# A change to a kernel

A Trainium2 kernel in raw Bass. Each change is traced through the code before it is run; then its result is given, and at the end why.

## The inputs

From the reference program:

~~~python
kernel_name = 'mk_lm_tower_d1_tok_ids2048_r4_fe0bb3'
~~~

The reference program's inputs, by name, type and shape:

~~~text
x: int32 [2, 1024]
L0_tok_hot_token_ids: int32 [8000]
L0_tok_hot_emb_w: float32 [8000, 512]
L0_tok_cold_emb_w: float32 [24000, 128]
L0_tok_proj_w: float32 [512, 128]
L0_attn_w_project: float32 [1536, 512]
L0_attn_w_out: float32 [512, 512]
L0_ffn_Wr: float32 [16, 512]
L0_ffn_bias: float32 [16]
L0_ffn_Wg: float32 [16, 512, 256]
L0_ffn_Wu: float32 [16, 512, 256]
L0_ffn_Wd: float32 [16, 256, 512]
L0_ffn_sWg: float32 [512, 256]
L0_ffn_sWu: float32 [512, 256]
L0_ffn_sWd: float32 [256, 512]
~~~

## The kernel

This version passes the check below. Parts that the changes do not touch are left out, as marked.

~~~python
from contextlib import ExitStack
import concourse.bass as bass
from concourse import mybir
F32 = mybir.dt.float32
F32R = mybir.dt.float32r
BF16 = mybir.dt.bfloat16
I32 = mybir.dt.int32
U32 = mybir.dt.uint32
ALU = mybir.AluOpType
ACT = mybir.ActivationFunctionType
AX = mybir.AxisListType
P = 128
VOCAB, NUM_HOT, NUM_COLD = 32000, 8000, 24000
BATCH, SEQ, D = 2, 1024, 512
T = BATCH * SEQ
NT = T // P
KC = D // P
LATENT = 128
HEADS, HD = 16, 32
GROUPS, GH = HEADS // 4, 4
ATT_SCALE = float(HD) ** -0.5
QT = SEQ // P
LN_EPS = 1e-5
E, TOPK, FF = 16, 2, 256
W_EPS = 1e-9
HI = VOCAB // 256
HOT_P, HOT_C = 125, 64
SKIP = 100000.0
TILES = TOPK * T // P + E - 1
WRING = 4
LAG = 4
SPLIT0 = 5
SLOT_RING = 6
# ... lines 34 to 40 stand in the diff
        self.eng, self.sem, self.n = eng, sem, start
    def __call__(self, ins):
        ins.then_inc(self.sem, 1)
        self.n = self.n + 1
        self.eng.wait_ge(self.sem, self.n)
def build(nc, a, out):
    ctx = ExitStack()
    with ctx:
        def sb(name, shape, dt=F32, where=ctx):
            return where.enter_context(nc.sbuf_tensor(name, shape, dt))
        def sem(name):
            return ctx.enter_context(nc.semaphore(name))
        ident = sb("ident", [P, P])
        ident_bf = sb("ident_bf", [P, P], BF16)
        tri_bf = sb("tri_bf", [P, P], BF16)
        ones_bf = sb("ones_bf", [P, P], BF16)
        mask_bf = sb("mask_bf", [P, P], BF16)
        iota_bf = sb("iota_bf", [P, 256], BF16)
        half_neg = sb("half_neg", [P, 1])
        iota_e = sb("iota_e", [P, E])
        iota_p128 = sb("iota_p128", [P, T // P])
        iota_j = sb("iota_j", [P, TILES])
        iota_f = sb("iota_f", [P, P])
        tok_no1 = sb("tok_no1", [P, NT])
        upto_e = sb("upto_e", [P, E, E])
        psum = ctx.enter_context(nc.psum_tensor("psum", [P, 8, 512], F32))
        def bank(i, n=1):
            return psum[:, i:i + n, :].rearrange("p a n -> p (a n)")
        xn2_dram = nc.dram_tensor("xn2_scratch", [T, D], F32, kind="Internal").ap()
        h_dram = nc.dram_tensor("h_scratch", [T, D], F32, kind="Internal").ap()
        xnT = sb("xnT", [P, KC, T])
# ... lines 72 to 106 left out
        projT = tk("projT", [LATENT, D])
        hot_all = tk("hot_all", [P, NT, D])
# ... lines 109 to 112 left out
        stats = tk("stats", [P, 2, 6])
        mv = tk("mv", [P, 2, 2])
        rstd = tk("rstd", [P, 2])
        xn = tk("xn", [P, 2, D])
        tok_ctx.close()
        attnT = sb("attnT", [P, GROUPS * T])
        att_ctx = ExitStack()
        ak = lambda name, shape, dt=F32: sb(name, shape, dt, att_ctx)
        w_unit = ak("w_unit", [P, KC, 3 * P])
        full = ak("full", [P, 2, 512])
        part_hi = ak("part_hi", [P, 2, SEQ], F32R)
        part_lo = ak("part_lo", [P, 2, SEQ], F32R)
        q_stack, k_stack, v_unit = [], [], []
        for b in range(BATCH):
            v_unit.append(ak(f"v_unit{b}", [P, QT, P]))
            q_stack.append(ak(f"q_stack{b}", [P, GH, SEQ], F32R))
            k_stack.append(ak(f"k_stack{b}", [P, GH, SEQ], F32R))
        nmax = ak("nmax", [P, 4])
        probs = [ak(f"probs{i}", [P, SEQ]) for i in range(PSLOTS)]
        probsT = [ak("probsT0", [P, GH, SEQ - P]), ak("probsT1", [P, GH, SEQ])]
        z_sum = ak("z_sum", [P, 2, GH])
        z_rec = ak("z_rec", [P, 2, GH])
        z_inv = ak("z_inv", [P, 2, GH, HD])
        z_rows = ak("z_rows", [P, 2, P])
        att_ctx.close()
        acc = sb("acc", [P, NT, D])
        op_ctx = ExitStack()
        wo_hi = sb("wo_hi", [P, KC, D], F32R, op_ctx)
        wo_lo = sb("wo_lo", [P, KC, D], F32R, op_ctx)
        at_hi = sb("at_hi", [P, 2, D], F32R, op_ctx)
# ... lines 143 to 154 stand in the diff
        wr = sb("wr", [P, KC, E])
        bias = sb("bias", [P, E])
        xn2 = sb("xn2", [P, 2, D])
        stats2 = sb("stats2", [P, 2, 6])
        mv2 = sb("mv2", [P, 2, 2])
        rstd2 = sb("rstd2", [P, 2])
        ws_hi = sb("ws_hi", [P, KC + 2, D], F32R)
        ws_lo = sb("ws_lo", [P, KC + 2, D], F32R)
        w_dn = sb("w_dn", [P, WRING, 2, D])
        ws_full = w_dn[:, :, :, :].rearrange("p s k n -> p (s k) n")
        xs_hi = sb("xs_hi", [P, 2, D], F32R)
        xs_lo = sb("xs_lo", [P, 2, D], F32R)
        gs_hi = sb("gs_hi", [P, 2, FF], F32R)
        gs_lo = sb("gs_lo", [P, 2, FF], F32R)
        logits = sb("logits", [P, NT, E])
        row_red = sb("row_red", [P, NT])
        probs_e = sb("probs_e", [P, NT, E])
        top_v = sb("top_v", [P, NT, 8])
        top_i = sb("top_i", [P, NT, 8], U32)
        top_f = sb("top_f", [P, NT, TOPK])
        w_sum = sb("w_sum", [P, NT])
        w_top = sb("w_top", [P, NT, TOPK])
        oh_e = sb("oh_e", [P, TOPK, NT, E])
        oh_any = sb("oh_any", [P, NT, E], BF16)
        count_e = sb("count_e", [P, E])
        tiles_e = sb("tiles_e", [P, E])
        tiles_to = sb("tiles_to", [P, E])
        tiles_to_i = sb("tiles_to_i", [P, E], I32)
        base_e = sb("base_e", [P, E])
        pos_all = sb("pos_all", [P, NT, E])
        pos_pick = sb("pos_pick", [P, NT, E])
# ... lines 186 to 189 left out
        tile_e = sb("tile_e", [P, TILES])
        tile_e_i = sb("tile_e_i", [P, TILES], I32)
        slot_hi = sb("slot_hi", [P, SLOT_RING, 2, TILES])
        slot_f = sb("slot_f", [P, TILES])
        slot_tok = sb("slot_tok", [P, TILES], I32)
        slot_w = sb("slot_w", [P, TILES])
        slot_pad = sb("slot_pad", [P, TILES])
        slot_out = sb("slot_out", [P, TILES], I32)
# ... lines 198 to 205 left out
        s_athi = sem("attention_tile_high_ready")
        s_atlo = sem("attention_tile_low_ready")
        s_rtw = sem("router_weights_loaded")
        s_hl = [sem(f"h_loaded{i}") for i in range(NT)]
        s_sw = sem("shared_weights_loaded")
        s_wshi = sem("shared_weights_high_ready")
        s_wslo = sem("shared_weights_low_ready")
        s_xshi = sem("shared_rows_high_ready")
        s_xslo = sem("shared_rows_low_ready")
        s_gshi = sem("shared_gated_high_ready")
        s_op = sem("output_projected")
        s_acc = sem("residual_ready")
        s_var2 = sem("variance2_ready")
        s_rstd2 = sem("rstd2_ready")
        s_xn2 = sem("xn2_ready")
        s_xst = [sem(f"xn2_stored{i}") for i in range(2)]
        s_x2T = sem("xn2_turned")
        s_x2C = sem("xn2T_ready")
        s_lg = sem("logits_summed")
        s_lgc = sem("logits_copied")
        s_shift = sem("logits_shifted")
        s_exp = sem("router_exp_ready")
        s_oh = sem("choices_ready")
        s_rank = sem("ranks_summed")
        s_slot = sem("slot_onehots_ready")
        s_slotm = sem("slot_matmuls_done")
        s_plan = sem("plan_ready")
        s_gu = sem("gate_up_ready")
        s_silu = sem("silu_ready")
        s_gated = sem("gated_ready")
        s_gT = sem("gated_turned")
# ... lines 237 to 243 stand in the diff
        s_wr = sem("expert_weights_ready")
        s_yadd = sem("y_added")
        s_pad = sem("spare_rows_stored")
        s_out = sem("out_stored")
        s_w = sem("unit_weights_loaded")
        s_fill = sem("projection_ready")
        s_fact = sem("projection_copied_by_act")
        s_fdve = sem("projection_copied_by_dve")
        s_hi = sem("high_parts_ready")
        s_lo = sem("low_parts_ready")
        s_stack = [sem(f"stacks_loaded{b}") for b in range(BATCH)]
        s_S = sem("scores_ready")
        s_M = sem("row_max_ready")
        s_E = sem("probs_ready")
        s_T = sem("probs_turned")
        s_Ca = sem("probsT_copied_by_act")
        s_Cd = sem("probsT_copied_by_dve")
        s_Zr = sem("z_reciprocal_ready")
        s_Z = sem("z_inverse_ready")
        s_PV = sem("heads_summed")
        s_ZR = sem("z_rows_ready")
        s_AT = sem("attnT_ready")
        s_in = sem("ids_loaded")
        s_proj = sem("projT_loaded")
        s_const = sem("constants_ready")
        s_pool = sem("pool_step")
        s_dve = sem("dve_step")
        s_act = sem("act_step")
        s_ohhi = sem("hot_onehot_hi_ready")
        s_ohlo = sem("hot_onehot_lo_ready")
        s_row = sem("hot_row_part_ready")
        s_chunk = sem("even_chunk_part_ready")
        s_chunk_act = sem("odd_chunk_part_ready")
        s_table = sem("table_summed")
        s_seen = sem("seen_counted")
        s_zero = sem("gather_buffers_zeroed")
        s_zeros = sem("zero_row_ready")
        s_base = sem("base_summed")
        s_tab = sem("tables_ready")
        s_toh = sem("token_onehot_ready")
        s_tohT = sem("token_onehot_turned")
        s_tohC = sem("token_onehot_copied")
# ... lines 286 to 292 stand in the diff
        s_cvec = sem("cold_projected")
        s_h = sem("h_ready")
        s_hst = sem("h_stored")
        s_var = sem("variance_ready")
        s_rstd = sem("rstd_ready")
        s_xn = sem("xn_ready")
        s_xT = sem("xn_turned")
        s_xC = sem("xnT_ready")
        block = ctx.enter_context(nc.Block())
        BATCHES = 4
        PER = NT // BATCHES
        HEAD = 16
        STACKED = 16 * 8 * GH
        STEPS = QT * GH
        FILLS = 6
        def turned_banks(i):
            return 1 if i < 4 else 2
        def copier(i, h, k):
            return "dve" if k else "act"
        banks = [(i, h, k) for i in range(QT) for h in range(GH) for k in range(turned_banks(i))]
        UB = len(banks)
        UCOPY = {e: sum(copier(*x) == e for x in banks) for e in ("act", "dve")}
        def bank_no(i, h, k):
            return banks.index((i, h, k))
        def copies(e, upto):
            return sum(copier(*x) == e for x in banks[:upto])
        def wait_bank_free(pe, u, n):
            m = n - 2
            x = banks[m % UB]
            v = u if m >= 0 else u - 1
            e = copier(*x)
            pe.wait_ge(s_Ca if e == "act" else s_Cd, HEAD + v * UCOPY[e] + copies(e, m % UB + 1))
        def load_w(sp, g):
            sp.dma_start(w_unit[:, :, :], a["wqkv"][g] if isinstance(g, int) else
                         a["wqkv"][bass.ds(g, 1), :, :, :].rearrange("o p k n -> (o p) k n")).then_inc(s_w, 16)
        def stack(sp, u, b, sides=(0, 1), first=False):
            if not first:
                sp.wait_ge(s_S, HEAD + (u - 1) * STEPS)
            for side in sides:
                st = (q_stack, k_stack)[side][b]
                sp.wait_ge(s_lo, HEAD + 4 * u + 2 * side + 2)
                for r in range(4):
                    low = r % 2 if side == 0 else r // 2
                    src = part_lo if low else part_hi
                    for h in range(GH):
                        sp.dma_start(st[32 * r:32 * r + 32, h, :].bitcast(F32),
                                     src[32 * h:32 * h + 32, side, :].bitcast(F32)).then_inc(s_stack[b], 16)
        def att_sp(sp):
# ... lines 341 to 346 left out
            with sp.Fori(0, GROUPS - 1) as g:
# ... lines 348 to 351 left out
        def split_part(pool, u, b, side, half, loaded):
            c = slice(half * 512, half * 512 + 512)
            pool.wait_ge(s_fact if side == 0 else s_fdve, HEAD + 3 * u + half + 1)
            if loaded is not None:
                pool.wait_ge(s_stack[1 - b], loaded)
            passed(pool)
            pool.tensor_copy(part_hi[:, side, c], full[:, side, :]).then_inc(s_hi, 1)
            pool.wait_ge(s_hi, HEAD + 4 * u + 2 * side + half + 1)
            pool.tensor_tensor(part_lo[:, side, c], full[:, side, :],
                               part_hi[:, side, c].bitcast(F32), ALU.subtract).then_inc(s_lo, 1)
        def att_pool(pool):
            def split(u, b, loaded):
                for side in range(2):
                    for half in range(2):
                        split_part(pool, u, b, side, half, loaded)
# ... lines 367 to 370 left out
            with pool.Fori(0, GROUPS - 1) as g:
                group(g, False)
            group(GROUPS - 1, True)
        def fill_evac(eng, who, u, f, b):
            src = bank(7)
            n = HEAD + FILLS * u + f + 1
            if f in (0, 1) and who == "act":
                eng.wait_ge(s_fill, n)
                eng.wait_ge(s_lo, HEAD + 4 * u + (f if f else -2))
                eng.activation(full[:, 0, :], src, ACT.Copy, scale=-ATT_SCALE).then_inc(s_fact, 1)
# ... lines 381 to 392 left out
        def fill_piece(pe, u, b, f, k, loads):
# ... lines 394 to 397 left out
            if f < 4:
                side, half = f // 2, f % 2
                t0 = b * SEQ + half * 512
                mm = pe.matmul(bank(7), w_unit[:, k, side * P:(side + 1) * P], xnT[:, k, t0:t0 + 512],
                               start=(k == 0), stop=(k == KC - 1), skip_group_check=True)
            else:
                t0 = b * SEQ + ((f - 4) * 4 + k) * P
                for c in range(KC):
                    mm = pe.matmul(bank(7)[:, k * P:(k + 1) * P], xnT[:, c, t0:t0 + P],
                                   w_unit[:, c, 2 * P:3 * P], start=(c == 0), stop=(c == KC - 1))
            if k == KC - 1:
                mm.then_inc(s_fill, 1)
        def att_pe(pe):
            def scores(u, b, n):
# ... lines 412 to 415 left out
                for c0 in range(0, (i + 1) * P, 512):
                    c1 = min(max((i + 1) * P, c0 + 256), c0 + 512)
                    own = c0 <= i * P < c1
                    mm = pe.matmul(dst[:, c0:c1], qs, k_stack[b][:, h, c0:c1], start=True, stop=not own)
                    if own:
                        mm = pe.matmul(dst[:, i * P:(i + 1) * P], ident_bf[:, :], mask_bf[:, :], start=False,
                                       stop=True)
                mm.then_inc(s_S, 1)
            def turn(u, n):
                i, h = n // GH, n % GH
                pe.wait_ge(s_E, HEAD + u * STEPS + n + 1)
                for k in range(turned_banks(i)):
                    m = bank_no(i, h, k)
                    wait_bank_free(pe, u, m)
                    for j in range(4 * k, min(4 * k + 4, i + 1)):
                        mm = pe.transpose(bank(4 + m % 2)[:, (j - 4 * k) * P:(j - 4 * k + 1) * P],
                                          probs[n % PSLOTS][:, j * P:(j + 1) * P], ident[:, :])
                    mm.then_inc(s_T, 1)
            def heads(u, b, i):
# ... lines 435 to 443 left out
                pe.transpose(bank(6)[:, P:2 * P], z_inv[:, i % 2, :, :].rearrange("p h d -> p (h d)"),
                             ident[:, :]).then_inc(s_PV, 1)
# ... lines 446 to 469 left out
            with pe.Fori(0, GROUPS - 1) as g:
# ... lines 471 to 490 left out
        def att_act(act):
            def exp(u, n):
# ... lines 493 to 500 left out
                act.activation(probs[n % PSLOTS][:, 0:(i + 1) * P], bank(2 * (n % 2), 2)[:, 0:(i + 1) * P], ACT.Exp,
                               bias=nmax[:, n % 4:n % 4 + 1], scale=-1.0,
# ... lines 503 to 522 left out
            with act.Fori(0, GROUPS - 1) as g:
# ... lines 524 to 530 left out
        def att_dve(dve):
# ... lines 532 to 544 left out
            def normalize(u, b, i, g):
                dve.wait_ge(s_ZR, HEAD + u * QT + i + 1)
                dst = attnT[:, bass.ds(g * T + (b * SEQ + i * P), P)]
                dve.tensor_tensor(dst, bank(6)[:, 0:P], z_rows[:, i % 2, :], ALU.mult).then_inc(s_AT, 1)
            def unit(u, b, g, pg, nxt):
                for n in range(STEPS):
# ... lines 551 to 555 left out
                    elif pg is not None:
                        copy_turned(dve, "dve", u - 1, STEPS + n - 2)
                    if n % GH == 0:
                        if n:
                            z_invert(u, n // GH - 1)
                        elif pg is not None:
                            z_invert(u - 1, QT - 1)
                    if n % GH == 3:
                        if n > GH:
                            normalize(u, b, n // GH - 1, g)
                        elif pg is not None:
                            normalize(u - 1, 1 - b, QT - 1, pg)
            unit(0, 0, 0, None, True)
            with dve.Fori(0, GROUPS - 1) as g:
# ... lines 570 to 584 left out
        LAST = TILES - 1
        SHARED = NT
# ... lines 587 to 589 left out
        def moe_sp(sp):
# ... lines 591 to 608 left out
            for c in range(NT):
                sp.wait_ge(s_xn2, c + 1)
                sp.dma_start(xn2_dram[c * P:(c + 1) * P, :], xn2[:, c % 2, :]).then_inc(s_xst[c % 2], 16)
            def load(e, s):
                src_gu = a["wgu"][bass.ds(e, 1), :, :, :].rearrange("o p k n -> (o p) k n")
                src_dn = a["wd"][bass.ds(e, 1), :, :, :].rearrange("o p k n -> (o p) k n")
# ... lines 615 to 630 left out
            sp.dma_start(out[T:T + P, :], acc[:, 0, :]).then_inc(s_pad, 16)
            sp.wait_ge(s_plan, PLANNED)
            with sp.Fori(1, E // WRING) as m:
                for s in range(WRING):
                    done = sp.value_load(tiles_to_i[0:1, bass.ds(WRING * m + (s - WRING), 1)], min_val=0,
                                         max_val=TILES)
                    sp.wait_ge(s_y, done + SHARED)
                    load(WRING * m + s, s)
                    ready(m, s)
            sp.wait_ge(s_yadd, 16 * TILES)
        def moe_pool(pool):
# ... lines 642 to 647 left out
            def split_weights(c):
                w = (KC + 2) * D // NT
                part = lambda x: x.rearrange("p k n -> p (k n)")[:, c * w:(c + 1) * w]
                if c == 0:
                    pool.wait_ge(s_sw, 32)
                pool.tensor_copy(part(ws_hi[:, :, :]), part(ws_full[:, 0:KC + 2, :])).then_inc(s_wshi, 1)
                pool.wait_ge(s_wshi, c + 1)
                pool.tensor_tensor(part(ws_lo[:, :, :]), part(ws_full[:, 0:KC + 2, :]),
                                   part(ws_hi[:, :, :]).bitcast(F32), ALU.subtract).then_inc(s_wslo, 1)
            def split_rows(c):
                s = c % 2
                src = xnT[:, :, c * P:(c + 1) * P]
                pool.wait_ge(s_x2C, c + 1)
                if c >= 2:
                    pool.wait_ge(s_gu, c - 1)
                hi = xs_hi[:, s, :].rearrange("p (k n) -> p k n", k=KC)
                lo = xs_lo[:, s, :].rearrange("p (k n) -> p k n", k=KC)
                pool.tensor_copy(hi, src).then_inc(s_xshi, 1)
                pool.wait_ge(s_xshi, c + 1)
                pool.tensor_tensor(lo, src, hi.bitcast(F32), ALU.subtract).then_inc(s_xslo, 1)
            for c in range(NT):
                pool.wait_ge(s_var2, c + 1)
                if c >= 2:
                    pool.wait_ge(s_xn2, c - 1)
                pool.tensor_tensor(rstd2[:, c % 2:c % 2 + 1], mv2[:, c % 2, 1:2], half_neg[:, :],
                                   ALU.pow).then_inc(s_rstd2, 1)
                if 0 <= c - SPLIT0 < NT // 2:
                    split_weights(2 * (c - SPLIT0))
                    split_weights(2 * (c - SPLIT0) + 1)
                if c in (NT - 3, NT - 2):
                    split_rows(c - NT + 3)
            for c in range(2, NT):
# ... lines 680 to 694 stand in the diff
                pool.wait_ge(s_yc, j + 1)
                if j >= 1:
                    pool.wait_ge(s_yadd, 16 * j)
# ... lines 698 to 704 stand in the diff
            pool.wait_ge(s_out, 16 * NT)
            pool.wait_ge(s_pad, 16)
            passed(pool)
            for j in range(TILES):
                add(j)
                if j + GATHER_AHEAD < TILES:
                    gather(j + GATHER_AHEAD)
        def moe_act(act):
            def router_exp(q):
                r = slice(q * (NT // 2), (q + 1) * (NT // 2))
                act.wait_ge(s_shift, q + 1)
                act.activation(probs_e[:, r, :], logits[:, r, :], ACT.Exp).then_inc(s_exp, 1)
            def attention_high(c):
                if c >= 2:
                    act.wait_ge(s_op, c - 1)
                act.copy(at_hi[:, c % 2, :].rearrange("p (g n) -> p g n", g=GROUPS),
                         attn_tile(c)).then_inc(s_athi, 1)
            act.wait_ge(s_AT, ATT_DONE)
            for c in range(4):
                attention_high(c)
            for c in range(NT):
                act.wait_ge(s_x2T, c + 1)
                act.copy(xnT[:, :, c * P:(c + 1) * P],
                         bank(2 + c % 2).rearrange("p (k n) -> p k n", k=KC)).then_inc(s_x2C, 1)
                if c + 4 < NT:
                    attention_high(c + 4)
                if c == NT // 2 + 2:
                    router_exp(0)
            router_exp(1)
            def silu(n, p):
                act.wait_ge(s_gu, n + 1)
                if not isinstance(n, int) or n >= 2:
                    act.wait_ge(s_gated, n - 1)
                act.activation(silu_g[:, p, :], bank(2 + p)[:, 0:FF], ACT.Silu).then_inc(s_silu, 1)
            def turn_copy(n, p):
                act.wait_ge(s_gT, n + 1)
                if not isinstance(n, int) or n >= 2:
                    act.wait_ge(s_y, n - 1)
                act.copy(gated_T[:, p, :], bank(4 + p)[:, 0:FF]).then_inc(s_gC, 1)
            def turn_high(n):
                act.wait_ge(s_gT, n + 1)
                if n >= 2:
                    act.wait_ge(s_y, n - 1)
                act.copy(gs_hi[:, n % 2, :], bank(4 + n % 2)[:, 0:FF]).then_inc(s_gshi, 1)
            for n in range(SHARED):
# ... lines 750 to 781 stand in the diff
                s = c % 2
                dve.wait_ge(s_op, c + 1)
                dve.wait_ge(s_hl[c], 16)
                step(dve.tensor_tensor(acc[:, c, :], acc[:, c, :], bank(s), ALU.add))
                step(dve.bn_stats(stats2[:, s, :], acc[:, c, :]))
                step(dve.bn_aggr(mv2[:, s, :], stats2[:, s, :]))
                dve.tensor_scalar(mv2[:, s, 1:2], mv2[:, s, 1:2], LN_EPS, None, ALU.add).then_inc(s_var2, 1)
            def norm2(c):
                s = c % 2
                dve.wait_ge(s_rstd2, c + 1)
                if c >= 2:
                    dve.wait_ge(s_x2T, c - 1)
                    dve.wait_ge(s_xst[s], 16 * (c // 2))
                dve.tensor_scalar(xn2[:, s, :], acc[:, c, :], mv2[:, s, 0:1], rstd2[:, s:s + 1],
                                  ALU.subtract, ALU.mult).then_inc(s_xn2, 1)
            def logit(c):
                dve.wait_ge(s_lg, c + 1)
                if c == 0:
                    dve.wait_ge(s_rtw, 32)
                dve.tensor_tensor(logits[:, c, :], bank(4 + c % 2)[:, 0:E], bias[:, :], ALU.add).then_inc(s_lgc, 1)
            def over_e(x, tiles=NT):
                return x.unsqueeze(2).to_broadcast([P, tiles, E])
            def half_tiles(q):
                return slice(q * (NT // 2), (q + 1) * (NT // 2))
            def router_shift(q):
                r = half_tiles(q)
                dve.wait_ge(s_lgc, (q + 1) * (NT // 2))
                step(dve.tensor_reduce(row_red[:, r], logits[:, r, :], AX.X, ALU.max))
                dve.tensor_tensor(logits[:, r, :], logits[:, r, :], over_e(row_red[:, r], NT // 2),
                                  ALU.subtract).then_inc(s_shift, 1)
# ... lines 812 to 845 left out
            def weights():
# ... lines 847 to 852 left out
                for k in range(TOPK):
                    step(dve.tensor_tensor(oh_e[:, k, :, :], iota_e[:, :].unsqueeze(1).to_broadcast([P, NT, E]),
                                           over_e(top_f[:, :, k]), ALU.is_equal))
                dve.tensor_tensor(oh_any[:, :, :], oh_e[:, 0, :, :], oh_e[:, 1, :, :], ALU.add).then_inc(s_oh, 1)
            def places():
                dve.wait_ge(s_rank, 1)
                step(dve.tensor_copy(count_e[:, :], bank(0)[:, NT * E:NT * E + E]))
                ee = [P, E, E]
# ... lines 861 to 870 left out
            def choice_places():
                rank = bank(0)[:, 0:NT * E].rearrange("p (c e) -> p c e", e=E)
                step(dve.tensor_tensor(pos_all[:, :, :], rank, base_e[:, :].unsqueeze(1).to_broadcast([P, NT, E]),
# ... lines 874 to 881 left out
            def tile_experts():
                je = [P, TILES, E]
# ... lines 884 to 886 left out
                dve.tensor_scalar(tile_e_i[:, :], tile_e[:, :], float(E - 1), None, ALU.min).then_inc(s_plan, 1)
# ... lines 888 to 898 left out
            def slot_tokens():
                dve.wait_ge(s_slotm, TOPK * NT)
                dve.tensor_copy(slot_w[:, :], bank(1)[:, TILES:2 * TILES]).then_inc(s_plan, 1)
                step(dve.tensor_scalar(slot_f[:, :], bank(1)[:, 0:TILES], -1.0, None, ALU.add))
                dve.tensor_scalar(slot_tok[:, :], slot_f[:, :], 0.0, None, ALU.max).then_inc(s_plan, 1)
                step(dve.tensor_scalar(pad_row[:, :], tok_no1[:, 0:1], float(T), None, ALU.add))
                step(dve.tensor_scalar(slot_pad[:, :], slot_f[:, :], 0.0, pad_row[:, :], ALU.is_lt, ALU.mult))
                dve.tensor_tensor(slot_out[:, :], slot_pad[:, :], slot_f[:, :], ALU.add).then_inc(s_plan, 1)
            def gate(n, p):
                dve.wait_ge(s_silu, n + 1)
                if not isinstance(n, int) or n >= 2:
# ... lines 910 to 912 left out
            def turn_low(n):
                dve.wait_ge(s_gshi, n + 1)
                dve.tensor_tensor(gs_lo[:, n % 2, :], bank(4 + n % 2)[:, 0:FF], gs_hi[:, n % 2, :].bitcast(F32),
                                  ALU.subtract).then_inc(s_gC, 1)
            def shared_add(c):
                dve.wait_ge(s_y, c + 1)
# ... lines 919 to 921 left out
            for n in range(SHARED):
# ... lines 923 to 944 left out
            def row_copy(m, s, first):
                dve.wait_ge(s_xT2, 2 * m + (s + 1))
                if not first:
                    dve.wait_ge(s_gu, SHARED + 2 * m + (s - 1))
                dve.tensor_copy(x_T[:, s, :], bank(s)).then_inc(s_xC2, 1)
            shared_add(SHARED - 2)
            row_copy(0, 0, True)
            turn_low(SHARED - 1)
            row_copy(0, 1, True)
            shared_add(SHARED - 1)
            gate(SHARED, 0)
            with dve.Fori(1, TILES // 2) as m:
                row_copy(m, 0, False)
                gate(SHARED + 2 * m - 1, 1)
                row_copy(m, 1, False)
                gate(SHARED + 2 * m, 0)
            row_copy(TILES // 2, 0, False)
            gate(SHARED + LAST - 1, 1)
            gate(SHARED + LAST, 0)
        def moe_pe(pe):
            def shared_gate_up(n, k0, k1):
                p = n % 2
                if k0 == 0:
                    pe.wait_ge(s_xslo, n + 1)
                    if n >= 2:
                        pe.wait_ge(s_gated, n - 1)
                for k in range(k0, k1):
                    for t, (x, w) in enumerate(((xs_hi, ws_hi), (xs_lo, ws_hi), (xs_hi, ws_lo))):
                        mm = pe.matmul(bank(2 + p), x[:, p, k * P:(k + 1) * P], w[:, k, :],
                                       start=(k == 0 and t == 0), stop=(k == KC - 1 and t == 2),
                                       skip_group_check=True)
                if k1 == KC:
                    mm.then_inc(s_gu, 1)
            pe.wait_ge(s_AT, ATT_DONE)
            pe.wait_ge(s_wolo, KC)
            for c in range(NT + 3):
                if c < NT:
# ... lines 982 to 984 left out
                    for g in range(GROUPS):
                        for t, (x, w) in enumerate(((at_hi, wo_hi), (at_lo, wo_hi), (at_hi, wo_lo))):
                            mm = pe.matmul(bank(c % 2), x[:, c % 2, g * P:(g + 1) * P], w[:, g, :],
                                           start=(g == 0 and t == 0), stop=(g == GROUPS - 1 and t == 2))
                    mm.then_inc(s_op, 1)
                if 2 <= c <= NT + 1:
# ... lines 991 to 994 left out
                    for k in range(KC):
                        mm = pe.transpose(bank(2 + t % 2)[:, k * P:(k + 1) * P], xn2[:, t % 2, k * P:(k + 1) * P],
                                          ident[:, :])
                    mm.then_inc(s_x2T, 1)
# ... lines 999 to 1002 left out
                if c >= 3:
# ... lines 1004 to 1009 left out
                    for k in range(KC):
                        mm = pe.matmul(bank(4 + t % 2)[:, 0:E], xnT[:, k, t * P:(t + 1) * P], wr[:, k, :],
                                       start=(k == 0), stop=(k == KC - 1))
                    mm.then_inc(s_lg, 1)
            def ranks():
# ... lines 1015 to 1017 left out
                pe.matmul(b[:, 0:NT * E], tri_bf[:, :], flat, start=True, stop=False, skip_group_check=True)
                for c in range(NT):
                    if c < NT - 1:
                        pe.matmul(b[:, (c + 1) * E:NT * E].rearrange("p (c e) -> p c e", e=E), ones_bf[:, :],
                                  oh_any[:, c, :].unsqueeze(1).to_broadcast([P, NT - 1 - c, E]),
                                  start=False, stop=False, skip_group_check=True)
                    mm = pe.matmul(b[:, NT * E:NT * E + E], ones_bf[:, :], oh_any[:, c, :], start=False,
                                   stop=(c == NT - 1), skip_group_check=True)
                mm.then_inc(s_rank, 1)
            def slots(n0, n1):
                for n in range(n0, n1):
                    pe.wait_ge(s_slot, 3 * n + 3)
                    pe.matmul(bank(1)[:, 0:2 * TILES], slot_lo[:, n % SLOT_RING, :],
                              slot_hi[:, n % SLOT_RING, :, :].rearrange("p a n -> p (a n)"), start=(n == 0),
                              stop=(n == TOPK * NT - 1), skip_group_check=True).then_inc(s_slotm, 1)
            def gate_up(n, p, k0, k1, lhs, rhs):
                if k0 == 0 and (not isinstance(n, int) or n >= 2):
                    pe.wait_ge(s_gated, n - 1)
                for k in range(k0, k1):
                    mm = pe.matmul(bank(2 + p), lhs(k), rhs(k), start=(k == 0), stop=(k == KC - 1),
                                   skip_group_check=True)
                if k1 == KC:
                    mm.then_inc(s_gu, 1)
            def turn_gated(n, p):
                pe.wait_ge(s_gated, n + 1)
                if not isinstance(n, int) or n >= 2:
                    pe.wait_ge(s_gC, n - 1)
                for k in range(2):
                    mm = pe.transpose(bank(4 + p)[:, k * P:(k + 1) * P], gated[:, p, k * P:(k + 1) * P], ident[:, :])
                mm.then_inc(s_gT, 1)
            def shared_down(n):
                p = n % 2
                pe.wait_ge(s_gC, n + 1)
                if n >= 2:
                    pe.wait_ge(s_acc, n - 1)
                for k in range(2):
                    for t, (g, w) in enumerate(((gs_hi, ws_hi), (gs_lo, ws_hi), (gs_hi, ws_lo))):
                        mm = pe.matmul(bank(6 + p), g[:, p, k * P:(k + 1) * P], w[:, KC + k, :],
                                       start=(k == 0 and t == 0), stop=(k == 1 and t == 2))
                mm.then_inc(s_y, 1)
            for n in range(SHARED):
                if n:
                    shared_gate_up(n, 0, 2)
                    turn_gated(n - 1, (n - 1) % 2)
                    shared_gate_up(n, 2, KC)
                if n >= 1:
                    shared_down(n - 1)
                if n == 3:
# ... lines 1066 to 1102 stand in the diff
                for k in range(2):
                    mm = pe.matmul(bank(6 + p), gated_T[:, p, k * P:(k + 1) * P],
                                   w_dn[:, bass.ds(half, 1), k, :].rearrange("p o n -> p (o n)"), start=(k == 0),
# ... lines 1106 to 1122 stand in the diff
            sp.dma_start(tok_ids[:, :], a["tok_ids"]).then_inc(s_in, 16)
            sp.dma_start(projT[:, :], a["projT"]).then_inc(s_proj, 16)
            sp.wait_ge(s_zeros, 1)
            per = NT // ZERO_PARTS
            for k in range(ZERO_PARTS):
                sp.dma_start(hot_all[:, k * per:(k + 1) * per, :],
                             xn[:, 0, :].unsqueeze(1).to_broadcast([P, per, D])).then_inc(s_zero, 16)
            sp.dma_start(cold_all[:, :, :],
                         xn[:, 0, 0:LATENT].unsqueeze(1).to_broadcast([P, NT, LATENT])).then_inc(s_zero, 16)
            sp.wait_ge(s_table, 1)
            load_w(sp, 0)
            for c in range(NT):
                sp.wait_ge(s_h, c + 1)
                sp.dma_start(h_dram[c * P:(c + 1) * P, :], hot_vec[c][:, :]).then_inc(s_hst, 16)
                if c == NT - LAG:
                    stack(sp, 0, 0, (0,), first=True)
            stack(sp, 0, 0, (1,), first=True)
            att_sp(sp)
            moe_sp(sp)
        @block.gpsimd
        def _(pool):
            for s in (s_lo, s_hi):
                pool.sem_inc(s, HEAD)
            pool.memset(xn[:, 0, :], 0.0).then_inc(s_zeros, 1)
            for m, v in ((ident, 0.0), (ident_bf, 0.0), (tri_bf, 1.0), (mask_bf, 0.0)):
                pool.memset(m[:, :], v).then_inc(s_pool, 1)
            pool.memset(ones_bf[:, :], 1.0).then_inc(s_const, 1)
            pool.memset(half_neg[:, :], -0.5).then_inc(s_const, 1)
            pool.iota(iota_bf[:, :], pattern=[[1, 256]], base=0, channel_multiplier=0,
                      allow_small_or_imprecise_dtypes=True).then_inc(s_const, 1)
# ... lines 1153 to 1156 left out
            for m, pattern, base, rows in (
                    (iota_e, [[1, E]], 0, 0), (iota_p128, [[P, T // P]], 0, 0), (iota_j, [[1, TILES]], 0, 0),
# ... lines 1159 to 1163 left out
            pool.affine_select(out=upto_e[:, :, :], in_=upto_e[:, :, :], compare_op=ALU.is_ge, fill=0.0, base=0,
                               pattern=[[1, E], [-1, E]], channel_multiplier=0).then_inc(s_moec, 1)
            pool.wait_ge(s_pool, 4)
            for m in (ident, ident_bf):
# ... lines 1168 to 1174 left out
            for c in range(NT):
                pool.wait_ge(s_rows, c // PER + 1)
                pool.indirect_dma_start(
                    out=cold_lat[c][:, :], out_offset=None, in_=a["cold_emb"],
                    in_offset=bass.IndirectOffsetOnAxis(ap=cold_row[:, c:c + 1], axis=0),
                    bounds_check=NUM_COLD - 1, oob_is_err=False).then_inc(s_coldg[c], 16)
                pool.indirect_dma_start(
                    out=hot_vec[c][:, :], out_offset=None, in_=a["hot_emb"],
                    in_offset=bass.IndirectOffsetOnAxis(ap=hot_row[:, c:c + 1], axis=0),
                    bounds_check=NUM_HOT - 1, oob_is_err=False).then_inc(s_hotg[c], 16)
                if c >= LAG + 1:
                    inv_std(pool, c - LAG - 1)
            for c in range(NT - LAG - 1, NT):
                inv_std(pool, c)
                if c < NT - 1:
                    half = c - NT + LAG + 1
                    split_part(pool, 0, 0, half // 2, half % 2, None)
# ... lines 1192 to 1194 left out
        def _(act):
# ... lines 1196 to 1198 left out
            for c in range(HOT_C):
                act.wait_ge(s_ohhi, c + 1)
                act.activation(oh_hi_row[:, c, :], oh_hi[:, c, :], ACT.Copy, scale=row64[:, :]).then_inc(s_row, 1)
                if c % 2:
                    act.wait_ge(s_ohlo, c + 1)
                    act.activation(oh_lo[:, c, 1, :], oh_lo[:, c, 0, :], ACT.Copy,
                                   scale=chunk1[:, c:c + 1]).then_inc(s_chunk_act, 1)
# ... lines 1206 to 1209 left out
            for c in range(NT + 3):
# ... lines 1211 to 1215 left out
                if c >= 3:
                    t = c - 3
                    act.wait_ge(s_xT, t + 1)
                    act.copy(xnT[:, :, t * P:(t + 1) * P],
# ... lines 1220 to 1225 left out
        def _(dve):
# ... lines 1227 to 1292 left out
            def embed(c):
                s = c % 2
                dve.wait_ge(s_cvec, c + 1)
                dve.wait_ge(s_hotg[c], 16)
# ... lines 1297 to 1323 left out
        def _(pe):
# ... lines 1325 to 1327 left out
            for c in range(HOT_C):
# ... lines 1329 to 1333 left out
                mm = pe.matmul(bank(0)[0:HI, 256:512], oh_hi_row[:, c, :], oh_lo[:, c, 0, :],
                               start=False, stop=(c == HOT_C - 1), skip_group_check=True)
            mm.then_inc(s_table, 1)
            for k in range(2):
                pe.wait_ge(s_toh, 8 * k + 8)
                for c in range(8):
                    mm = pe.transpose(bank(2 + k).bitcast(BF16)[0:HI, c * P:(c + 1) * P], tok_oh[:, 8 * k + c, :],
                                      ident_bf[:, :])
                mm.then_inc(s_tohT, 1)
# ... lines 1343 to 1357 left out
            for c in range(NT + 3):
                if c < NT:
# ... lines 1360 to 1362 left out
                    pe.transpose(bank(6 if c % 2 else 0)[:, 0:P], cold_lat[c][:, :],
                                 ident[:, :]).then_inc(s_coldT, 1)
# ... lines 1365 to 1373 left out
                if c >= 3:
# ... lines 1375 to 1378 left out
                    for k in range(KC):
                        mm = pe.transpose(bank(2 + t % 2)[:, k * P:(k + 1) * P], xn[:, t % 2, k * P:(k + 1) * P],
                                          ident[:, :])
                    mm.then_inc(s_xT, 1)
# ... lines 1383 to 1389 left out
def layouts(f):
    import numpy as np
    c = np.ascontiguousarray
    def gate_up(wg, wu):
        return c(np.concatenate([wg, wu], -1).reshape(-1, KC, P, D).transpose(0, 2, 1, 3))
    def down(wd):
        return c(wd.reshape(-1, FF // P, P, D).transpose(0, 2, 1, 3))
    return {
        "tok_ids": c(f["x"].reshape(NT, P).T),
# ... lines 1399 to 1401 left out
        "projT": c(f["L0_tok_proj_w"].T),
        "wqkv": c(f["L0_attn_w_project"].reshape(3, GROUPS, P, KC, P).transpose(1, 4, 3, 0, 2)
                  .reshape(GROUPS, P, KC, 3 * P)),
        "woT": c(f["L0_attn_w_out"].T.reshape(KC, P, D).transpose(1, 0, 2)),
        "wrT": c(f["L0_ffn_Wr"].T.reshape(KC, P, E).transpose(1, 0, 2)),
        "bias": c(np.broadcast_to(f["L0_ffn_bias"], (P, E))),
# ... lines 1408 to 1412 left out
def kernel(**inputs):
# ... lines 1414 to 1421 left out
    out = nc.dram_tensor("out_0", (T + P, D), F32, kind="ExternalOutput").ap()
    build(nc, aps, out)
    r = run_bass_kernel_spmd(nc, [arrays], core_ids=[0])
    return r.results[0]["out_0"][:T].reshape(BATCH, SEQ, D)
~~~

## The check

Each version is built for the chip and then run in the instruction-level simulator with its race detector on. The run must end, and the outputs must be finite and agree with the reference within bounds. A version can fail by a data race, a semaphore race, a deadlock, NaN or inf, wrong values, a read of memory that it has not written, or a refusal by the build. The simulator fills memory that was never written with NaN and refuses most reads of bytes that still belong to an earlier tile.

## Change 1, to the kernel above

~~~diff
--- before.py
+++ after.py
@@ -34,7 +34,8 @@
 SLOT0 = 6
 FILL0 = NT // BATCH + 3
 PSLOTS = 2
-GATHER_AHEAD = 4
+ROUTED_RING = 8
+GATHER_AHEAD = 6
 ZERO_PARTS = 4
 class Chain:
     def __init__(self, eng, sem, start=0):
@@ -143,12 +144,13 @@
         at_lo = sb("at_lo", [P, 2, D], F32R, op_ctx)
         op_ctx.close()
         wo = acc[:, NT - KC:NT, :]
-        x_rows = [sb(f"x_rows{i}", [P, D]) for i in range(2)]
+        half_cols = lambda i, side: xnT[:, i // 2, side * SEQ + (i % 2) * D:side * SEQ + (i % 2) * D + D]
+        x_rows = [half_cols(i, 0) for i in range(ROUTED_RING)]
+        y_rows = [half_cols(i, 1) for i in range(ROUTED_RING)]
         x_T = sb("x_T", [P, 2, D])
         silu_g = sb("silu_g", [P, 2, FF])
         gated = sb("gated", [P, 2, FF])
         gated_T = sb("gated_T", [P, 2, FF])
-        y_sb = sb("y_sb", [P, 2, D])
         slot_lo = sb("slot_lo", [P, SLOT_RING, P])
         cmp_j = sb("cmp_j", [P, TILES, E])
         cmp_e = sb("cmp_e", [P, E, E])
@@ -237,7 +239,6 @@
         s_gC = sem("gated_T_ready")
         s_y = sem("down_ready")
         s_yc = sem("y_copied")
-        s_xg = [sem(f"rows_gathered{i}") for i in range(2)]
         s_xT2 = sem("rows_turned")
         s_xC2 = sem("rows_T_ready")
         s_wl = [sem(f"expert_loaded{i}") for i in range(WRING)]
@@ -286,7 +287,8 @@
         s_look = sem("lookup_multiplied")
         s_looked = sem("lookup_reduced")
         s_rows = sem("row_numbers_ready")
-        s_hotg = [sem(f"hot_gathered{i}") for i in range(NT)]
+        s_xg = [sem(f"rows_gathered{i}") for i in range(ROUTED_RING)]
+        s_hotg = s_xg + [sem(f"hot_gathered{i}") for i in range(ROUTED_RING, NT)]
         s_coldg = [sem(f"cold_gathered{i}") for i in range(NT)]
         s_coldT = sem("cold_turned")
         s_coldC = sem("cold_copied")
@@ -680,15 +682,16 @@
                 split_rows(c)
             for s in range(2):
                 pool.wait_ge(s_xst[s], 16 * (NT // 2))
+            pool.wait_ge(s_xslo, NT)
             pool.wait_ge(s_plan, PLANNED)
             def gather(j):
-                s = j % 2
-                if j >= 2:
-                    pool.wait_ge(s_xT2, j - 1)
-                    pool.wait_ge(s_xg[s], 16 * (j // 2))
+                s = j % ROUTED_RING
+                if j >= ROUTED_RING:
+                    pool.wait_ge(s_xT2, j - ROUTED_RING + 1)
+                    pool.wait_ge(s_xg[s], 16 * (j // ROUTED_RING + 1))
                     passed(pool)
                 pool.indirect_dma_start(
-                    out=x_rows[s][:, :], out_offset=None, in_=xn2_dram,
+                    out=x_rows[s], out_offset=None, in_=xn2_dram,
                     in_offset=bass.IndirectOffsetOnAxis(ap=slot_tok[:, j:j + 1], axis=0),
                     bounds_check=T - 1, oob_is_err=False).then_inc(s_xg[s], 16)
             def add(j):
@@ -698,7 +701,7 @@
                 passed(pool)
                 pool.indirect_dma_start(
                     out=out, out_offset=bass.IndirectOffsetOnAxis(ap=slot_out[:, j:j + 1], axis=0),
-                    in_=y_sb[:, j % 2, :], in_offset=None, bounds_check=T + P - 1, oob_is_err=True,
+                    in_=y_rows[j % ROUTED_RING], in_offset=None, bounds_check=T + P - 1, oob_is_err=True,
                     compute_op=ALU.add).then_inc(s_yadd, 16)
             for j in range(GATHER_AHEAD):
                 gather(j)
@@ -750,32 +753,23 @@
                 if n >= 1:
                     turn_high(n - 1)
                 silu(n, n % 2)
-            def routed(m, s, first, added):
-                n = SHARED + 2 * m + s
-                q = 1 - s
-                if first:
-                    turn_high(n - 1)
+            def y_scale(j):
+                act.wait_ge(s_y, SHARED + j + 1)
+                if j >= ROUTED_RING:
+                    act.wait_ge(s_yadd, 16 * (j - ROUTED_RING + 1))
+                act.activation(y_rows[j % ROUTED_RING], bank(6 + j % 2), ACT.Copy,
+                               scale=slot_w[:, j:j + 1]).then_inc(s_yc, 1)
+            for j in range(TILES):
+                if j == 0:
+                    turn_high(SHARED - 1)
+                    act.wait_ge(s_xslo, NT)
                 else:
-                    turn_copy(n - 1, q)
-                silu(n, s)
-                if not first:
-                    y_scale(n - 1, q, added)
-            def y_scale(n, q, added):
-                act.wait_ge(s_y, n + 1)
-                if added is not None:
-                    act.wait_ge(s_yadd, added)
-                act.activation(y_sb[:, q, :], bank(6 + q), ACT.Copy,
-                               scale=slot_w[:, bass.ds(n - SHARED, 1)]).then_inc(s_yc, 1)
-            routed(0, 0, True, None)
-            routed(0, 1, False, None)
-            routed(1, 0, False, None)
-            routed(1, 1, False, 16)
-            with act.Fori(2, TILES // 2) as m:
-                routed(m, 0, False, 16 * (2 * m - 2))
-                routed(m, 1, False, 16 * (2 * m - 1))
-            routed(TILES // 2, 0, False, 16 * (LAST - 2))
+                    turn_copy(SHARED + j - 1, (j - 1) % 2)
+                silu(SHARED + j, j % 2)
+                if j >= 1:
+                    y_scale(j - 1)
             turn_copy(SHARED + LAST, 0)
-            y_scale(SHARED + LAST, 0, 16 * (LAST - 1))
+            y_scale(LAST)
         def moe_dve(dve):
             step = Chain(dve, s_dve2)
             def residual(c):
@@ -1066,37 +1060,39 @@
                     ranks()
                 if SLOT0 < n <= SLOT0 + 7:
                     slots(5 * (n - SLOT0 - 1), min(5 * (n - SLOT0 - 1) + 5, TOPK * NT))
-            def turn_rows(m, s, first):
-                pe.wait_ge(s_xg[s], 16 * (m + 1))
-                if not first:
-                    pe.wait_ge(s_xC2, 2 * m + (s - 1))
+            def turn_rows(j):
+                pe.wait_ge(s_xg[j % ROUTED_RING], 16 * (j // ROUTED_RING + 2))
+                if j >= 2:
+                    pe.wait_ge(s_xC2, j - 1)
                 for k in range(KC):
-                    mm = pe.transpose(bank(s)[:, k * P:(k + 1) * P], x_rows[s][:, k * P:(k + 1) * P], ident[:, :])
+                    mm = pe.transpose(bank(j % 2)[:, k * P:(k + 1) * P],
+                                      x_rows[j % ROUTED_RING][:, k * P:(k + 1) * P], ident[:, :])
                 mm.then_inc(s_xT2, 1)
-            def routed(m, s, before, after):
-                n = SHARED + 2 * m + s
-                e = pe.value_load(tile_e_i[0:1, bass.ds(2 * m + s, 1)], min_val=0, max_val=E - 1)
+            def routed(j):
+                n, s = SHARED + j, j % 2
+                e = pe.value_load(tile_e_i[0:1, j:j + 1], min_val=0, max_val=E - 1)
                 half = pe.snap(e % WRING)
-                half_before = expert_half(2 * m + (s - 1)) if before else None
+                half_before = expert_half(j - 1) if j else None
                 pe.wait_ge(s_wr, e + 1)
-                pe.wait_ge(s_xC2, 2 * m + (s + 1))
+                pe.wait_ge(s_xC2, j + 1)
                 lhs = lambda k: x_T[:, s, k * P:(k + 1) * P]
                 rhs = lambda k: w_gu[:, bass.ds(half, 1), k, :].rearrange("p o n -> p (o n)")
                 gate_up(n, s, 0, 2, lhs, rhs)
                 turn_gated(n - 1, 1 - s)
                 gate_up(n, s, 2, KC, lhs, rhs)
-                if after is not None:
-                    turn_rows(*after)
-                if before:
-                    down_of(n - 1, 1 - s, 2 * m + (s - 1), half_before)
+                if j < LAST:
+                    turn_rows(j + 1)
+                if j:
+                    down_of(j - 1, half_before)
                 else:
                     shared_down(SHARED - 1)
             def expert_half(j):
-                e = pe.value_load(tile_e_i[0:1, bass.ds(j, 1)], min_val=0, max_val=E - 1)
+                e = pe.value_load(tile_e_i[0:1, j:j + 1], min_val=0, max_val=E - 1)
                 return pe.snap(e % WRING)
-            def down_of(n, p, j, half):
-                pe.wait_ge(s_gC, n + 1)
-                if isinstance(j, int) and j < 2:
+            def down_of(j, half):
+                p = j % 2
+                pe.wait_ge(s_gC, SHARED + j + 1)
+                if j < 2:
                     pe.wait_ge(s_acc, SHARED + j - 1)
                 else:
                     pe.wait_ge(s_yc, j - 1)
@@ -1106,17 +1102,11 @@
                                    stop=(k == 1))
                 mm.then_inc(s_y, 1)
             pe.wait_ge(s_plan, PLANNED)
-            turn_rows(0, 0, True)
-            routed(0, 0, False, (0, 1, True))
-            routed(0, 1, True, (1, 0, False))
-            routed(1, 0, True, (1, 1, False))
-            with pe.Fori(2, TILES // 2) as m:
-                routed(m - 1, 1, True, (m, 0, False))
-                routed(m, 0, True, (m, 1, False))
-            routed(TILES // 2 - 1, 1, True, (TILES // 2, 0, False))
-            routed(TILES // 2, 0, True, None)
+            turn_rows(0)
+            for j in range(TILES):
+                routed(j)
             turn_gated(SHARED + LAST, 0)
-            down_of(SHARED + LAST, 0, LAST, expert_half(LAST))
+            down_of(LAST, expert_half(LAST))
         @block.sync
         def _(sp):
             sp.dma_start(hot_ids[:, :], a["hot_ids"]).then_inc(s_in, 16)
~~~

### Trace

1. Hunks in order.
 - Constants: `ROUTED_RING = 8`, `GATHER_AHEAD` 4 to 6.
 - Buffers: `x_rows` and `y_rows` become eight views each of `xnT`; `y_sb` and the two old `x_rows` go.
 - Semaphores: `s_xg` grows from 2 to 8 and becomes the first eight entries of `s_hotg`.
 - Pool: a new wait `s_xslo >= NT`; `gather` uses ring 8 and count `16 * (j // 8 + 1)`; `add` reads `y_rows[j % 8]`.
 - ScalarE: the dynamic loop is replaced by an unrolled one; `y_scale` waits on `s_yadd` with distance 8; a new wait `s_xslo >= NT`.
 - TensorE: `turn_rows`, `routed`, `down_of` are unrolled, with the wait `16 * (j // 8 + 2)`.

2. Shapes. `xnT` is `[P, KC, T]` = [128, 4, 2048]. `half_cols(i, side)` takes `xnT[:, i // 2, side*1024 + (i%2)*512 : +512]`. For i = 0..7, i // 2 is 0..3, inside KC = 4. Side 0 covers columns 0–1023, side 1 covers 1024–2047. For i = 0: k 0, 0–511; i = 1: k 0, 512–1023; i = 7: k 3, 512–1023. The y views lie 1024 higher. The sixteen views partition `xnT` exactly, with no overlap. Each is a 2-D [128, 512] F32 pattern, contiguous in the row. `out=x_rows[s]` is an AP already, so the missing `[:, :]` is right, and `x_rows[...][:, k*P:(k+1)*P]` slices an AP.

3. Counts. TILES = 2*2048/128 + 15 = 47, LAST = 46, SHARED = 16. 46 % 2 = 0, so the last bank parity 0 agrees with `turn_copy(SHARED + LAST, 0)` and `turn_gated(SHARED + LAST, 0)`.

4. Who still reads or writes `xnT` when the first gather lands? Writers in this phase: `act.copy(xnT[...])` for c = 0..15. Readers: the logits matmuls on TensorE, and `split_rows` on GpSimd, `src = xnT[...]`. `split_rows(c)` issues the hi copy, waits `s_xshi`, then lo, incrementing `s_xslo`. `s_xslo >= 16` therefore says all sixteen lo subtractions, and through the wait on `s_xshi` all hi copies, are complete. If Pool completes in order, count 16 is all sixteen; the count needs every increment anyway, as 16 is the total. The TensorE wait `pe.wait_ge(s_xslo, n + 1)` reaches 16 at n = 15, so 16 is the total.
 The logits matmuls: `s_lg` leads to `dve` logit, `s_lgc`, router shift, exp, choices, ranks, then the plan. Pool waits `s_plan >= PLANNED` before gathering, which follows `slot_tokens` behind all of these. So side 0 gathers are ordered after the logit matmuls. The attention-phase projection reads of `xnT` precede `s_AT`. This closes for x views.

5. The y views on ScalarE. First write is `y_scale(0)`, issued at j = 1 after `act.wait_ge(s_xslo, NT)` at j = 0 and after `s_y >= 17`. `s_y` at 17 follows TensorE `down_of(0)`, behind `pe.wait_ge(s_plan, PLANNED)` and `slot_w`, and all logit matmuls precede it on TensorE. ScalarE's own earlier `xnT` writes: the `s_x2C` increments were consumed by `split_rows`. Closed, including the WAW.

6. Can the ScalarE wait on `s_xslo` deadlock? `split_rows(c)` for c ≥ 2 needs `s_gu >= c - 1`; c = 15 needs 14, i.e. shared gate_up 0..13. ScalarE at this point has issued `silu(15)`, which waits `s_gu >= 16`, which needs `s_xslo >= 16` already. The wait is met when reached. Pool's own wait is behind its own `split_rows`. No cycle.

7. Semaphore sharing. `s_hotg[c]` gets 16 from the embedding gather of chunk c, so `s_xg[0..7]` start the MoE phase at 16. Is that consistent with each use? `dve.wait_ge(s_hotg[c], 16)` in `embed` is met in the token phase. Routed gather j brings `s_xg[j % 8]` to 16*(j//8 + 2): j = 0 gives 32, j = 8 gives 48, j = 46 (slot 6, j//8 = 5) gives 112. `turn_rows` waits exactly that. In `gather(j)`, j ≥ 8, the wait is `16 * (j // 8 + 1)`: j = 8 waits 32, the value after gather 0. Right; j = 16 waits 48. The count includes one earlier increment, matching.
 Could the embedding wait at 16 be met by a routed gather? Routed gathers are issued after `s_plan`, which depends on every `embed`. No ambiguous increment. Any other `s_hotg` use would be in omitted lines; the only printed reader is `embed`.

8. Is `s_hotg` list length 16? `s_xg` 8 plus `range(8, 16)` = 8. Total 16. Semaphores drop from NT + 2 to NT, two fewer.

9. Ring reuse on x. `gather(8)` waits `s_xT2 >= 1`: turn_rows(0) finished. `gather(j)` waits `s_xT2 >= j - 7`, i.e. turn of j-8 done. Order in Pool: gathers 0–5, then the waits on `s_out`, `s_pad`, then add(0), gather(6), add(1), gather(7), add(2), gather(8). At add(2), `s_yc >= 3` already implies turns 0..2 done. Last: add(40) then gather(46); s = 6, `s_xT2 >= 39`. Closed.

10. Does TensorE get gather j in time without a cycle? `turn_rows(6)` is inside `routed(5)`, before `down_of(4)`. It needs gather(6), issued after add(0), which needs `s_yc >= 1`: `y_scale(0)` on ScalarE at j = 1 after `silu(17)`, needing `s_y >= 17`, given by `down_of(0)` in `routed(1)`. Fine. Generally `turn_rows(j+1)` in `routed(j)` needs add(j - 5), needing `y_scale(j-5)` and down_of(j-5), in `routed(j-4)`. add also waits `s_yadd >= 16*j`, of earlier adds. No cycle.

11. y ring. `y_scale(j)` for j ≥ 8 waits `s_yadd >= 16*(j-7)`: j = 8 waits 16, add(0) done reading y slot 0. Adds are serialised by `pool.wait_ge(s_yadd, 16 * j)` before add(j), so that count is exact for each. Could that stall the gather? `y_scale(8)` waits add(0), which needs only `y_scale(0)`. No cycle. j = 46 waits 16*39, add(38), slot 6 = 46 % 8. Right.

12. Does ScalarE's order still mesh with the others? Trip j: `turn_copy(16+j-1, (j-1)%2)`, `silu(16+j, j%2)`, `y_scale(j-1)`. Old `routed(0,1)` was turn_copy, silu, `y_scale(n-1)`: old `routed(0,1,False,None)` has `not first`, so the same. `turn_copy(n)` now always has int n, and `n >= 2` gives `act.wait_ge(s_y, n-1)`; for n = 16, `s_y >= 15`. `gated_T[:, p]` for n = 18 waits `s_y >= 17`: down_of(0), the last reader of slot 0. Same as before. Bank for `y_scale(j)`: `bank(6 + j % 2)`, and `down_of` writes `bank(6 + p)`, p = j % 2. `down_of(j)` for j ≥ 2 waits `s_yc >= j - 1`, i.e. y_scale(j-2) done. For j < 2, `s_acc >= 15 + j`: shared_add of chunk 14 + j, parity agreeing. Good.

13. TensorE `routed(j)`: `s_xC2 >= j + 1` as before (2m+s+1). `turn_rows(j)` with j ≥ 2 waits `s_xC2 >= j - 1`: DVE row_copy(j-2) has drained bank j%2. Old: first row per slot excluded, else `2m + s - 1`, equal. Banks 0 and 1 before j = 0: bank 0 held ranks, bank 1 slots; both consumed before `s_plan` reached PLANNED. DVE's `row_copy` still runs a dynamic loop with `s_xT2 >= 2m+s+1`; the total is 47 turns: 2 + 2*22 + 1 = 47. Closed.

14. Register pressure on TensorE. The unrolled code does two `value_load`s plus two `snap`s per trip, 47 trips, about 94 loads and 94 snaps. Formerly these stood in roughly eight static bodies (three before the loop, two inside, two after, plus the last `expert_half`): about fifteen `value_load`s. Do the values free their registers? `value_load` and `snap` return register values; the code holds `e` and `half` in Python locals, and `half` is captured by the lambda `rhs`. Each `routed` call ends with its locals dropped. The Trainium skill does not give a register count or lifetime; register allocation is the builder's, and the earlier straight-line bodies already chained several of these with no explicit release. The SP loader also does four `value_load`s per body. This remains a residual risk, not a shown fault.

15. `tile_e_i[0:1, j:j + 1]` has static index j ≤ 46 < 47, legal. `slot_w[:, j:j + 1]` is a [P,1] scale pointer, with `slot_w` written under `s_plan`. Does ScalarE order itself after `slot_w`? Through `s_y >= 17` from TensorE, which passed `pe.wait_ge(s_plan, PLANNED)`. The `slot_tok` reader, Pool, waits `s_plan` itself.

16. Memory lifetime. `xnT` is `sb("xnT", ...)` in the main context, not `tk` or `ak`, so nothing else is allocated over it. `x_rows` and `y_sb` removal frees 2*2 KiB + 4 KiB = 8 KiB per partition, so space shrinks. But later tensors shift in address: `acc` and `op_ctx` precede the removed names. After `op_ctx.close()`, `wo_hi`, `wo_lo`, `at_hi`, `at_lo` (8 + 8 + 4 + 4 = 24 KiB) are overlaid by what follows: formerly `x_rows` 4, `x_T` 4, `silu_g` 2048*2 = 4 KiB (2*256*4 = 2 KiB), `gated` 2, `gated_T` 2, `y_sb` 4, `slot_lo` 6*128*4 = 3 KiB, `cmp_j` 47*16*4 = 3008 B, `cmp_e` 1 KiB, then the omitted line(s) and `wr`, `bias`, `xn2`.

17. Which tensors now fall inside those 24 KiB = 24576 B? Old sum: 4096 + 4096 + 2048*3 + 4096 + 3072 + 3008 + 1024 = 25536 B, so the old list through `cmp_e` just covered the 24 KiB, and `wr`, `bias`, `xn2` stood beyond it. New: drop 8192 gives 17344 B after `cmp_e`. The remaining gap to 24576 is 7232 B. What stands between `cmp_e` and `wr`? The diff's context shows `slot_lo`, `cmp_j`, `cmp_e` as new lines 154–156, and `wr` follows at line 155 of the old numbering (old hunk 143–154 ends at `cmp_e`). So `wr` follows directly.

18. New offsets from the base of the overlay: `wr` 4*16*4 = 256 B at 17344–17600; `bias` 64 B to 17664; `xn2` 4096 B to 21760; `stats2` 48 B to 21808; `mv2` 16 B, `rstd2` 8 B to about 21832; `ws_hi` 6*512*4 = 12288 B from about 21832 to 34120. Overlay: `wo_hi` 0–8192, `wo_lo` 8192–16384, `at_hi` 16384–20480, `at_lo` 20480–24576. So `wr`, `bias` and `xn2`'s first 2816 B now share bytes with `at_hi`; the rest of `xn2`, `stats2`, `mv2`, `rstd2` and the head of `ws_hi` share bytes with `at_lo`. Padding of small tensors would only move these by tens of bytes.

19. Are these live at the same time? `at_hi` is written by `attention_high(c)` for c = 0..15 and `attention_high(c + 4)` is issued during the norm loop. `xn2[:, s, :]` is written by `norm2(c)` from c = 0, in the same loop in which output projections of later chunks read `at_hi` (`x[:, c % 2, ...]`). `norm2(0)` waits `s_rstd2 >= 1` and comes after `residual(1)`, which waited `s_op >= 2`; TensorE then can still read `at_hi[:, 0, :]` and `at_hi[:, 1, :]` for c = 2, 3, .... Slot 0 of `xn2` at 17664–19712 covers parts of `at_hi` slots 0 (16384–18432) and 1 (18432–20480). Nothing orders `norm2(0)` with ScalarE's writing of `at_hi` for c = 3. Also `wr`, loaded with `s_rtw` and read by the logits matmuls, shares `at_hi` slot 0 and would be overwritten by `attention_high`.

20. Does the allocator really reuse the space in stack order? `tok_ctx.close()` and `att_ctx.close()` followed by new allocations show that intent, and the notion of a tensor freed at context exit is the base of the whole layout: `attnT` and `acc` are allocated after such closes. The old sum exceeding 24576 by only 960 B, with the early list made of tensors first used after the projection, is consistent with this purpose. The start after `op_ctx.close()` is the base of `wo_hi`, as `acc` sits below it.

21. The list before `wr` was exactly what may alias the projection buffers: `x_rows`, `x_T`, `silu_g`, `gated`, `gated_T`, `y_sb`, `slot_lo`, `cmp_j`, `cmp_e` all wait for later phases. The removal of 8192 B pulls phase-concurrent tensors into the region. The finding holds on any schedule: `xn2` writes on VectorE and `at_hi` reads on TensorE are unordered.

22. Ranking. The rings and counts close. The overlay fault comes first: unordered accesses to the same bytes by `norm2`/`mv2`/`wr` loads and `at_hi`/`at_lo`, which the race detector meets before values are compared. The overwritten data would also give wrong values, yet later. The forecast is a data race.

Verdict before the run: it fails with a data race (chance of passing: 8 in 100).

### Result

The version failed with a data race.

~~~text
RaceCondition: Single-core race (core 0)
WRITE(at_hi) without proper synchronization with prior op WRITE(wr) that updates router_weights_loaded to 16, but this WRITE only waited on router_weights_loaded >= 0. The prior op is SDMA packets on HWDGE queue of SP (qSPDynamicHW) engines 0,1,2,3,4,5,6,7,8,9,10,11,12,13,14,15 (#301 on engine 0).
Prior Instruction I-304 :  SP DMACopy out=[dt.float32@wr_set:[[64, 128], [1, 64]]] in=[dt.float32@in_wrT_set:[[64, 128], [1, 64]]] queue=qSPDynamicHW mode=Copy oob_is_err=True cce_op=AluOpType.bypass single_packet=False ant_dge_precooked=True  update:S[router_weights_loaded]+=16
Current Instruction I-3329 : ACT TensorCopy wait:S[attnT_ready]>=80 out=[dt.float32r@at_hi_set:[[1024, 128], [1, 512]]] in=[dt.float32@attnT_set:[[8192, 128], [2048, 4], [1, 128]]]  update:S[attention_tile_high_ready]++1
~~~

## Trying a fix

Steps 18 and 19 found it: I-304 loads `wr` at overlay offset 17344, inside slot 0 of `at_hi`, which I-3329 writes after waiting only on `attnT_ready>=80`. Restoring the lost 8192 B before `slot_lo` returns `wr`, `bias`, `xn2` and everything later to their passing addresses.

~~~diff
--- before.py
+++ after.py
@@ -152,4 +152,5 @@
         gated = sb("gated", [P, 2, FF])
         gated_T = sb("gated_T", [P, 2, FF])
+        overlay_rest = sb("overlay_rest", [P, 4 * D])
         slot_lo = sb("slot_lo", [P, SLOT_RING, P])
         cmp_j = sb("cmp_j", [P, TILES, E])
~~~

The spacer is 4 * 512 * 4 = 8192 B, so `wr` starts at 25536, beyond the 24576 B overlay, and the space total equals the passing version's. Only `x_T`, `silu_g`, `gated` and `gated_T` sit 4096 B lower than before, inside the overlay, and they are written after the projections. The build already accepted the unrolled code. What remains is a hidden fault in the rings over `xnT` or in the shared gather semaphores, whose counts recount correctly. Chance of passing: 85 in 100.

The patched version passed the check.

The pass confirms that `wr` and all that follows are clear of the projection buffers again; the patched version was not run on a chip. It cures the overlap by placement and adds no order. It gives up the 8192 B that the change saved; the rings, the early gathers and the unrolled loops stay. The printed lines show no second place to mend. That `silu_g` and `gated` are first written after the projections rests in part on left-out lines, among them those that issue the shared gate and up matmuls of chunk 0; the run reported no race there.

## Why change 1 failed

The deciding rule comes from the code: space freed by a closed context may hold only tensors whose accesses are ordered against the old owner's accesses to the same bytes, with neither's data overwritten while it is still needed. Before the change the tensors from `x_rows` to `cmp_e` filled the region and 960 B more, and that size alone protected `wr`; no semaphore did.

A chip would be harmed too: the router weights and the attention tile share bytes while both are needed, and the Trainium skill's architecture overview calls unsynchronised access to one memory a real hazard (not run).

The trace in hindsight. Steps 16 to 19 decided it, and step 19 names the reported pair, `wr` against `attention_high`.

Step 16 is false in "`silu_g` 2048*2 = 4 KiB": 2 * 256 * 4 = 2048 B, the value its own parenthesis and step 17 use. Its "the omitted line(s)" before `wr` do not exist either, as step 17 finds. Step 11 is false in saying that add(0) "needs only `y_scale(0)`": Pool also waits on `s_out` and `s_pad` before it, as step 9 lists. The ring count does not change.

Step 20 rested on inferred allocator reuse; the message settles it. Step 19's "Nothing orders `norm2(0)`" and step 21's "holds on any schedule" rest in part on left-out lines, so the `xn2` pair is likely, not reported. The patched version has none of these overlaps. Its pass also leaves the register doubt of step 14 and the ring counts without an error in the simulator.

To carry over. When a change removes or shrinks tensors allocated after a closed context, add up the bytes again and check which later tensors slide into the freed region while its old owners are still in use.
